# A change to a kernel

A Trainium2 kernel in raw Bass. Each change is traced through the code before it is run; then its result is given, and at the end why.

## The inputs

The reference program's inputs, by name, type and shape:

~~~text
L0_attn_query: float32 [1, 1024, 256]
L0_attn_kv_k: float32 [32, 128, 256]
L0_attn_kv_v: float32 [32, 128, 256]
L0_attn_Wq: float32 [256, 256]
L0_attn_Wo: float32 [256, 256]
L0_ffn_router_w: float32 [8, 256]
L0_ffn_w1: float32 [8, 256, 64]
L0_ffn_w2: float32 [8, 64, 256]
L0_ffn_w3: float32 [8, 256, 64]
L0_c: float32 [1, 256]
L0_wmod: float32 [256, 1536]
L1_attn_key: float32 [2, 256, 256]
L1_attn_value: float32 [2, 256, 256]
L1_attn_Wqkv: float32 [768, 256]
L1_attn_Wproj: float32 [256, 256]
L1_attn_bproj: float32 [256]
L1_ffn_ln1_w: float32 [256]
L1_ffn_ln2_w: float32 [256]
L1_ffn_wq: float32 [256, 2048]
L1_ffn_wk: float32 [256, 2048]
L1_ffn_wv: float32 [256, 2048]
L1_ffn_wo: float32 [2048, 256]
L1_ffn_gate_w: float32 [16, 256]
L1_ffn_eg_w: float32 [16, 176, 256]
L1_ffn_eu_w: float32 [16, 176, 256]
L1_ffn_ed_w: float32 [16, 256, 176]
L1_ffn_sg_w: float32 [352, 256]
L1_ffn_su_w: float32 [352, 256]
L1_ffn_sd_w: float32 [256, 352]
L1_c: float32 [1, 256]
L1_wmod: float32 [256, 1536]
~~~

## The kernel

This version passes the check below. Parts that the changes do not touch are left out, as marked.

~~~python
from contextlib import ExitStack
import numpy as np
import concourse.bass as bass
from concourse import mybir
F32 = mybir.dt.float32
BF16 = mybir.dt.bfloat16
F32R = mybir.dt.float32r
ALU = mybir.AluOpType
ACT = mybir.ActivationFunctionType
AX = mybir.AxisListType
P = 128
T = 1024
TT = T // P
D = 256
# ... lines 15 to 26 stand in the diff
        ctx.callback(self.end)
    def end(self):
        for s in self.cleared:
# ... lines 30 to 33 left out
    def sb(self, name, shape, dt=F32):
        return self.ctx.enter_context(self.nc.sbuf_tensor(f"{self.tag}_{name}", shape, dt))
    def sem(self, name):
        self.sems.append(self.nc.alloc_semaphore(name=f"{self.tag}_{name}"))
        return self.sems[-1]
    def block(self):
        return self.ctx.enter_context(self.nc.Block())
CLEARED = []
def head_groups(first, last):
    return [(c, max(first, 8 * c), min(last, 8 * c + 8)) for c in range(DC) if max(first, 8 * c) < min(last, 8 * c + 8)]
def load_sums(eng, o4, o_dram, first, last, loaded):
# ... lines 45 to 52 stand in the diff
    nch = nk // 1024
    bu = 2 * nb
    iters = H // nb
    ring = 3
# ... lines 57 to 69 stand in the diff
        o_out = sb("o_out", [P, 2, QH], F32)
        max_part = sb("max_part", [P, 2, 4, nch], F32)
        zeros = sb("zeros", [P, nkt * HD], F32)
# ... lines 73 to 82 stand in the diff
        s1_full = sem("s1_full")
        s1_free = sem("s1_free")
        neg_ready = sem("neg_ready")
# ... lines 86 to 94 left out
        block = room.block()
# ... lines 96 to 100 left out
        def round_of(last):
            work = []
            for u in range(bu):
                for s in range(steps):
                    nu, c = (u + 1, s + shift) if s + shift < steps else (u + 2, s + shift - steps)
                    if not (last and nu >= bu):
                        work.append((u * steps + s, nu, c))
            return work
        def first_pass(last):
            out = list(enumerate(ahead + round_of(last)))
            return out[:len(ahead)], out[len(ahead):]
        chunks_round = bu * steps
        def filling(j):
# ... lines 114 to 133 stand in the diff
                        sp.wait_ge(o_stored[half], 16 * (H - nb + 1))
                    load_sums(sp, o4, o_dram, 0, H - nb, o4_loaded)
                for u in range(bu):
                    b, half = u // 2, u % 2
                    sp.wait_ge(o_full, it * bu + (u + 1))
# ... lines 139 to 159 stand in the diff
                z = zeros[:, :].rearrange("p (k d) -> p k d", d=HD)
                pool.tensor_tensor(v_ext[:, b, :, 0:HD], v, z, ALU.add).then_inc(v_ready, 1)
            def split_max(n):
                pool.wait_ge(neg_ready, n + 1)
                pool.tensor_tensor(max_bf[:, :, 0], neg_max[:, :], zeros[:, 0:4], ALU.add).then_inc(max_steps, 1)
                pool.wait_ge(max_steps, n * 3 + 1)
                pool.tensor_tensor(max_rest[:, :], neg_max[:, :], max_bf[:, :, 0],
                                   ALU.subtract).then_inc(max_steps, 1)
                pool.wait_ge(max_steps, n * 3 + 2)
                pool.tensor_tensor(max_bf[:, :, 1], max_rest[:, :], zeros[:, 0:4], ALU.add).then_inc(max_steps, 1)
# ... lines 170 to 183 stand in the diff
                    elif u % 2 == 1 and not last:
                        pool.wait_ge(o_full, it * bu + (u - 1))
                        copy_v(u // 2 - 1, it + 2)
# ... lines 187 to 212 stand in the diff
            def turn_maxima(it, u):
# ... lines 214 to 221 stand in the diff
                pe.wait_ge(exp_done, it * (bu * nkt) + (u * nkt + group * (n + 1)))
                if n == 0:
                    if u > 0:
# ... lines 225 to 266 stand in the diff
        def _(dve):
            def first_pass_chunk(it, numbered):
                n, (_, u, c) = numbered
                dve.wait_ge(s1_full, it * chunks_round + (n + 1))
                dve.tensor_reduce(max_part[:, u % 2, c // nch, c % nch:c % nch + 1],
                                  psum[:, 2 * (n % 2):2 * (n % 2) + 2, :], AX.XY, ALU.max).then_inc(s1_free, 1)
                if c == steps - 1:
                    dve.wait_ge(s1_free, it * chunks_round + (n + 1))
                    dve.tensor_reduce(neg_max[:, :], max_part[:, u % 2, :, :], AX.X, ALU.max,
                                      negate=True).then_inc(neg_ready, 1)
            dve.memset(v_ext[:, :, :, :], 0.0).then_inc(v_const, 1)
            dve.wait_ge(v_const, 1)
            dve.memset(v_ext[:, :, :, HD:HD + 1], 1.0).then_inc(v_const, 1)
# ... lines 280 to 286 left out
        def _(act):
            def take_sums(it, u):
                half = u % 2
                act.wait_ge(pv_done, it * (bu * groups) + (u + 1) * groups)
                act.wait_ge(o_stored[half], it * (16 * nb) + 16 * (u // 2 + 1))
                act.activation(o_out[:, half, :], psum[:, 7, :], ACT.Copy).then_inc(o_full, 1)
# ... lines 293 to 300 stand in the diff
                    put_rows(it, u + 1)
                act.wait_ge(s2_full, it * (bu * nkt) + (p + 1))
                if p >= pring and p % group == 0:
                    act.wait_ge(pv_done, it * (bu * groups) + (p - pring) // group + 1)
# ... lines 305 to 331 stand in the diff
        @block.sync
# ... lines 333 to 346 stand in the diff
def load_all(eng, loads, loaded):
    for dst, src in loads:
# ... lines 349 to 356 stand in the diff
    c_den = r.sb("c_den", [P, 2 * DC])
    c_rec = r.sb("c_rec", [P, 2 * DC])
# ... lines 359 to 368 left out
    def _(act):
        act.wait_ge(c_loaded, 16)
        act.activation(c_exp[:, :], c_sb[:, :], ACT.Exp, scale=-1.0).then_inc(exp_ready, 1)
        act.wait_ge(id_loaded, 16)
        act.activation(ident_bf[:, :], ident[:, :], ACT.Copy).then_inc(id_cast, 1)
        act.wait_ge(id_cast, 1)
    @block.vector
    def _(dve):
        dve.memset(ones[:, :], 1.0).then_inc(ones_ready, 1)
        dve.wait_ge(exp_ready, 1)
        dve.tensor_scalar(c_den[:, :], c_exp[:, :], 1.0, None, ALU.add).then_inc(silu_steps, 1)
# ... lines 380 to 382 left out
        dve.tensor_tensor(c_silu[:, :], c_sb[:, :], c_rec[:, :], ALU.mult).then_inc(silu_steps, 1)
        dve.wait_ge(silu_steps, 3)
# ... lines 385 to 391 stand in the diff
        dve.tensor_copy(mod_col[:, :], psum[:, 6, 0:12]).then_inc(gate_steps, 1)
        dve.wait_ge(gate_steps, 1)
        for i, (_, v) in enumerate(cols):
            if v in (1, 4):
                dve.tensor_scalar(mod_col[:, 2 * i:2 * i + 2], mod_col[:, 2 * i:2 * i + 2], 1.0, None,
                                  ALU.add).then_inc(gate_steps, 1)
        dve.wait_ge(rows_full, 1)
        dve.tensor_copy(mod_row[:, :, :], psum[:, 0:6, 0:D]).then_inc(gate_steps, 1)
        dve.wait_ge(gate_steps, 5)
        g = mod_row[:, 0:4, :]
        dve.tensor_scalar(sign2[:, :, :], g, 0.0, 2.0, ALU.is_ge, ALU.mult).then_inc(gate_steps, 1)
        dve.scalar_tensor_tensor(size[:, :, :], g, -1.0, g, ALU.mult, ALU.max).then_inc(gate_steps, 1)
# ... lines 404 to 433 left out
def normalise(nc, psum, tag, x, ident, rms, scale_col, bias_col, h_t, h_bf=None, scale_row=None, bias_row=None,
              h_nat=None, loads=()):
    two = scale_row is not None
    with ExitStack() as ctx:
# ... lines 438 to 446 left out
        steps, var_ready, std_ready = r.sem("steps"), r.sem("var_ready"), r.sem("std_ready")
        xn_ready, turned, taken, cast = r.sem("xn_ready"), r.sem("turned"), r.sem("taken"), r.sem("cast")
        next_loaded = r.sem("next_loaded")
        block = r.block()
        @block.sync
        def _(sp):
            load_all(sp, loads, next_loaded)
        @block.vector
        def _(dve):
            done = [0]
            def step(ins, n=1):
# ... lines 458 to 481 left out
            src = x
            if two:
# ... lines 484 to 494 left out
                src = h_nat
# ... lines 496 to 504 left out
        def _(pe):
            for t in range(TT):
                pe.wait_ge(xn_ready, t + 1)
                for c in range(DC):
                    mm = pe.transpose(psum[:, 2 * c + t // 4, (t % 4) * P:(t % 4 + 1) * P],
                                      xn[:, t, c * P:(c + 1) * P], ident[:, :])
                mm.then_inc(turned, 1)
        @block.scalar
        def _(act):
# ... lines 514 to 516 left out
            for i in range(2):
                act.wait_ge(turned, 4 * i + 4)
                for c in range(DC):
                    act.activation(h_t[:, c, i * 512:(i + 1) * 512], psum[:, 2 * c + i, :], ACT.Identity,
# ... lines 521 to 560 stand in the diff
                mm.then_inc(full, 1)
            if v_out is not None:
                for t in range(TT):
                    if t >= 4:
                        pe.wait_ge(v_taken, t - 3)
                    for k in range(DC):
                        mm = pe.matmul(psum[:, t % 4, 0:D], h_t[:, k, t * P:(t + 1) * P], w[:, k, names - 1, :],
                                       start=(k == 0), stop=(k == DC - 1))
# ... lines 569 to 586 stand in the diff
                    act.activation(v_sb[:, :, t, :], psum[:, t % 4, 0:D].rearrange("p (h d) -> p h d", d=HD),
# ... lines 588 to 642 stand in the diff
        w = r.sb("w", [P, DC, D])
        den4 = r.sb("den4", [P, 4, P])
# ... lines 645 to 648 left out
        add = r.sb("add", [P, 2, 2 * D])
        bias = r.sb("bias", [P, D])
        o_loaded, first_steps = r.sem("o_loaded"), r.sem("first_steps")
        w_loaded, den_loaded, den_steps, den_ready = (r.sem(n) for n in ("w_loaded", "den_loaded", "den_steps", "den_ready"))
        den_stored, wide_loaded, o_steps, o_ready = (r.sem(n) for n in ("den_stored", "wide_loaded", "o_steps", "o_ready"))
        full, add_done, x_done, bias_loaded, bias_done = (r.sem(n) for n in ("full", "add_done", "x_done", "bias_loaded", "bias_done"))
        block = r.block()
        @block.sync
        def _(sp):
            for g in range(4):
                sp.dma_start(den4[:, g, :], o_dram[:, 32 * g + HD, :].rearrange("h (c n) -> h c n", n=P)).then_inc(den_loaded, 16)
            load_sums(sp, o4, o_dram, H - nb, H, o_loaded)
        @block.gpsimd
        def _(pool):
            for g in (1, 2, 3):
                if g > 1:
                    pool.wait_ge(first_steps, g - 1)
                pool.tensor_tensor(o[:, 0, :], o4[:, 0, 0, :] if g == 1 else o[:, 0, :], o4[:, 0, g, :], ALU.add).then_inc(first_steps, 1)
        @block.scalar
        def _(act):
            if bias_dram is not None:
                act.dma_start(bias[:, :], bias_dram.broadcast_to([P, D])).then_inc(bias_loaded, 16)
            act.dma_start(w[:, :, :], w_dram.rearrange("(c p) n -> p c n", p=P)).then_inc(w_loaded, 16)
            act.wait_ge(den_ready, 1)
            act.dma_start(den_dram.rearrange("h (c n) -> (h c) n", n=P), rec[:, :]).then_inc(den_stored, 16)
            act.wait_ge(den_stored, 16)
            for c in range(DC):
                act.dma_start(rec_wide[:, c, :], den_dram[8 * c:8 * c + 8, :].unsqueeze(1).broadcast_to([8, HD, T])).then_inc(wide_loaded, 16)
        @block.vector
        def _(dve):
# ... lines 679 to 700 left out
            for half in range(2):
                cut = slice(half * 512, (half + 1) * 512)
# ... lines 703 to 716 left out
        def _(pe):
            pe.wait_ge(w_loaded, 16)
            for t in range(TT):
                if t % 4 == 0:
                    pe.wait_ge(o_ready, DC * (t // 4 + 1))
                for c in range(DC):
                    mm = pe.matmul(psum[:, t // 2, (t % 2) * D:(t % 2 + 1) * D], o[:, c, t * P:(t + 1) * P],
                                   w[:, c, :], start=(c == 0), stop=(c == DC - 1))
                mm.then_inc(full, 1)
def route(nc, psum, tag, h_t, w, ident, n_exp, top, n_rows, cw_dram):
    with ExitStack() as ctx:
# ... lines 728 to 735 left out
        full, steps, less_ready, exp_ready = (r.sem(n) for n in ("full", "steps", "less_ready", "exp_ready"))
        cw_ready, turned, cw_steps, stored = (r.sem(n) for n in ("cw_ready", "turned", "cw_steps", "stored"))
        block = r.block()
        @block.sync
        def _(sp):
            sp.wait_ge(cw_steps, 3)
            sp.dma_start(cw_dram, cw_t[0:n_rows, :]).then_inc(stored, 16)
            sp.wait_ge(stored, 16)
        @block.tensor
        def _(pe):
            for t in range(TT):
                for k in range(DC):
                    mm = pe.matmul(psum[:, 0, t * n_exp:(t + 1) * n_exp], h_t[:, k, t * P:(t + 1) * P], w[:, k, :],
                                   start=(k == 0), stop=(k == DC - 1))
            mm.then_inc(full, 1)
            pe.wait_ge(cw_ready, 1)
            for t in range(TT):
                mm = pe.transpose(psum[0:n_exp, 1 + t // 4, (t % 4) * P:(t % 4 + 1) * P], e[:, t, :], ident[:, :])
            mm.then_inc(turned, 1)
        @block.scalar
        def _(act):
            act.wait_ge(less_ready, 1)
            act.activation(e[:, :, :], s[:, :, :], ACT.Exp).then_inc(exp_ready, 1)
# ... lines 759 to 805 left out
        add = r.sb("add", [P, 2, 2 * D])
        hw_hi, hw_lo = r.sem("hw_hi"), r.sem("hw_lo")
        cw_loaded, w_ready, w2_ready = (r.sem(n) for n in ("cw_loaded", "w_ready", "w2_ready"))
        full, x1_done, silu_done, x3_done, hid_done, hw_done = (r.sem(n) for n in ("full", "x1_done", "silu_done", "x3_done", "hid_done", "hw_done"))
        y_full, add_done, x_done = (r.sem(n) for n in ("y_full", "add_done", "x_done"))
        block = r.block()
        pieces = [(m, half) for half in range(2) for m in range(mt)]
        @block.sync
        def _(sp):
            for m in range(mt):
                for j in range(P // ff):
                    e = m * (P // ff) + j
                    sp.dma_start(cw[ff * j:ff * j + ff, m, :], cw_dram[e:e + 1, :].broadcast_to([ff, T])).then_inc(cw_loaded, 16)
# ... lines 819 to 859 left out
        def _(pool):
            for n, (m, half) in enumerate(pieces):
                cut = slice(half * 512, (half + 1) * 512)
                pool.wait_ge(hw_hi, n + 1)
                pool.tensor_tensor(hid_parts[:, 1, m, cut], hid_w[:, m, cut], hid_parts[:, 0, m, cut], ALU.subtract).then_inc(hw_lo, 1)
# ... lines 865 to 894 left out
FH, FD = 16, 128
EXPERTS, TOP, HIDDEN = 16, 6, 176
# ... lines 897 to 900 left out
FF_SCALE = 1.0 / float(np.sqrt(np.float32(FD)))
# ... lines 902 to 906 left out
    pieces = len(plan)
# ... lines 908 to 920 left out
        probs = r.sb("probs", [P, 2, T])
# ... lines 922 to 932 left out
        mask_loaded, const_ready = r.sem("mask_loaded"), r.sem("const_ready")
# ... lines 934 to 939 left out
        block = r.block()
# ... lines 941 to 998 left out
            def split(it, n, each, parts, par, src, size, loaded, hi, lo, used=None):
                if n >= 1:
                    pool.wait_ge(loaded, it * (16 * each) + 16 * n)
                if used:
                    pool.wait_ge(*used)
                pool.tensor_tensor(parts[:, par, 0, :], src[:, :], zero[:, :].broadcast_to([P, size]), ALU.add).then_inc(hi, 1)
                pool.wait_ge(hi, it * each + (n + 1))
                pool.tensor_tensor(parts[:, par, 1, :], src[:, :], parts[:, par, 0, :], ALU.subtract).then_inc(lo, 1)
# ... lines 1007 to 1205 left out
def experts_high(nc, psum, t_t, gu_in, dn_in, gu_dram, down_dram, cw_dram, ident, x2, gate, x, out_dram):
    n_pos = 2 * UT
    lag = 2
    head_pos = 4
    iters = (n_pos - head_pos) // 4
    with ExitStack() as ctx:
# ... lines 1212 to 1222 left out
        w_loaded = [r.sem(f"w_loaded{i}") for i in range(2)]
# ... lines 1224 to 1227 left out
        y_taken, y_turned, gated_done, x_done, stored = (r.sem(n) for n in ("y_taken", "y_turned", "gated_done", "x_done", "stored"))
        x2_added = r.sem("x2_added")
        block = r.block()
# ... lines 1231 to 1301 left out
        def _(act):
# ... lines 1303 to 1312 left out
            def position(it, k):
# ... lines 1314 to 1335 left out
        def _(pool):
            def split(it, n):
                par = n % 2
                pool.wait_ge(gu_hi, it * 2 + (n + 1))
                pool.tensor_tensor(gu[:, par, 1, :], gu_in[:, par, :], gu[:, par, 0, :], ALU.subtract).then_inc(gu_lo, 1)
                pool.wait_ge(dn_hi, it * 2 + (n + 1))
                pool.tensor_tensor(dn[:, par, 1, :], dn_in[:, par, :], dn[:, par, 0, :], ALU.subtract).then_inc(dn_lo, 1)
# ... lines 1343 to 1350 left out
        def _(dve):
            def position(it, k):
# ... lines 1353 to 1361 left out
            for half in range(2):
                for c in range(DC):
                    dve.wait_ge(t_hi, DC * half + c + 1)
                    cut = slice(half * 512, (half + 1) * 512)
# ... lines 1366 to 1375 left out
def adaln_two_layers(nc, i, out):
    CLEARED.clear()
    with ExitStack() as ctx:
        def sb(name, shape, dt=F32):
            return ctx.enter_context(nc.sbuf_tensor(name, shape, dt))
        def scratch(name, shape, dt=F32):
            return nc.dram_tensor(name, shape, dt, kind="Internal").ap()
        psum = ctx.enter_context(nc.psum_tensor("psum", [P, 8, 512], F32))
        x = sb("x", [P, TT, D])
        h_t = sb("h_t", [P, DC, T])
        ident = sb("ident", [P, P])
        ident_bf = sb("ident_bf", [P, P], BF16)
        mod_col = sb("mod_col", [P, 12])
# ... lines 1389 to 1398 stand in the diff
        den0 = scratch("den0", [H, T])
        den1 = scratch("den1", [H, T])
        cw0 = scratch("cw0", [8, T])
        cw1 = scratch("cw1", [EXPERTS + 2, T])
        ln_w = sb("ln_w", [P, 2 * DC])
# ... lines 1404 to 1422 stand in the diff
            w_up = part.enter_context(nc.sbuf_tensor("w_up", [P, 2, DC, 512], F32))
            w_down = part.enter_context(nc.sbuf_tensor("w_down", [P, 4, D], F32))
            normalise(nc, psum, "n1", x, ident, False, mod_col[:, 6:8], mod_col[:, 4:6], h_t, h_bf,
                      loads=[(w_router[:, :, :], chunks(i["router0"])),
                             (w_up[:, 0, :, :], chunks(i["w1"])), (w_up[:, 1, :, :], chunks(i["w3"])),
                             (w_down[:, :, :], chunks(i["w2"]))])
            route(nc, psum, "r0", h_t, w_router, ident, 8, 2, 8, cw0)
            experts_low(nc, psum, h_bf, w_up, w_down, cw0, gates[:, 1, :], x)
        with ExitStack() as part:
# ... lines 1432 to 1441 stand in the diff
            qk_in = part.enter_context(nc.sbuf_tensor("qk_in", [P, 2 * DC * FD], F32))
            wv_in = part.enter_context(nc.sbuf_tensor("wv_in", [P, 2 * DC * FD], F32))
            wo_in = part.enter_context(nc.sbuf_tensor("wo_in", [P, D], F32))
            normalise(nc, psum, "n3", x, ident, True, ln_w[:, 0:2], None, h_t, None, mod_row[:, 5, :], mod_row[:, 4, :], x2,
                      [(qk_in[:, :], i["wqk2"][0, :, :]), (wv_in[:, :], i["wv2"][0, :, :]), (wo_in[:, :], i["wo2"][0, :, :])])
            wide_attention(nc, psum, h_t, qk_in, wv_in, wo_in, i["wqk2"], i["wv2"], i["wo2"], i["mask"], ident, x2)
            gu_in = part.enter_context(nc.sbuf_tensor("gu_in", [P, 2, 2 * DC * P], F32))
            dn_in = part.enter_context(nc.sbuf_tensor("dn_in", [P, 2, D], F32))
            w_router = part.enter_context(nc.sbuf_tensor("w_router1", [P, DC, EXPERTS], F32))
            normalise(nc, psum, "n4", x2, ident, True, ln_w[:, 2:4], None, h_t,
                      loads=[(w_router[:, :, :], chunks(i["router1"])), (gu_in[:, 0, :], i["w_gu"][0]), (dn_in[:, 0, :], i["w_dn"][0])])
# ... lines 1453 to 1500 left out
~~~

## The check

Each version is built for the chip and then run in the instruction-level simulator with its race detector on. The run must end, and the outputs must be finite and agree with the reference within bounds. A version can fail by a data race, a semaphore race, a deadlock, NaN or inf, wrong values, a read of memory that it has not written, or a refusal by the build. The simulator fills memory that was never written with NaN and refuses most reads of bytes that still belong to an earlier tile. The race detector takes semaphore waits and drains, with what follows from them, as order. Queue order serves between TensorE's matmuls and transposes, except in the row-tile case below; on another engine it does not order a compute instruction's write after an earlier compute instruction's read, whatever the distance. It also counts as data races, when nothing orders them, two engines on one PSUM bank and 32-partition quadrant, reads included; two matmuls from different row tiles of one tiling mode into one bank and quadrant; and two Pool instructions in which different Q7 cores both read or both write the same 16 partitions, the cores being counted from each operand's start partition. A wait on an engine's compute instruction covers its earlier compute instructions. Most reads of SBUF or PSUM bytes last written under another tensor's name are refused, padding included.

## Change 1, to the kernel above

~~~diff
--- before.py
+++ after.py
@@ -15,12 +15,10 @@
 DC = D // P
 H = 16
 HD = 16
-NPROD = 6
-KROWS = NPROD * HD
-MROW = 96
-SROWS = MROW + 3
-PRODUCTS = [(0, 0, 0, 3), (48, 0, 1, 2), (80, 0, 2, 1)]
 QH = 512
+STRIP = 64
+MROWS = 3
+HIGH, LOW_K, LOW_Q = MROWS, 32, 48
 class Room:
     def __init__(self, nc, ctx, tag, cleared):
         self.nc, self.ctx, self.tag, self.cleared, self.sems = nc, ctx, tag, cleared, []
@@ -45,8 +43,9 @@
     for c, lo, hi in head_groups(first, last):
         for g in range(4):
             eng.dma_start(o4[HD * (lo - 8 * c):HD * (hi - 8 * c), c, g, :], o_dram[lo:hi, 32 * g:32 * g + HD, :]).then_inc(loaded, 16)
-def attention_core(nc, psum, ident_bf, tag, nkt, nb, k_parts, q_parts, v_dram, o_dram, o4):
+def attention_core(nc, psum, ident_bf, tag, nkt, nb, k_dram, q_dram, v_dram, o_dram, o4):
     nk = nkt * P
+    per_strip = nk // 2
     steps = nkt // 2
     shift = 3
     turn_at = nkt - 2
@@ -57,13 +56,13 @@
     group = 4
     pring = 2 * group
     groups = nkt // group
-    loads = 16 * 2 * len(PRODUCTS)
-    pe_head, act_head = 8, pring
+    lag = 2
     with ExitStack() as ctx:
         room = Room(nc, ctx, tag, CLEARED)
         sb, sem = room.sb, room.sem
-        k_rows = sb("k_rows", [P, nb, nk], BF16)
-        q_rows = sb("q_rows", [P, nb, T], BF16)
+        k_in = sb("k_in", [P, per_strip], F32)
+        k_rows = sb("k_rows", [P, nb, per_strip], F32R)
+        q_rows = sb("q_rows", [P, nb, T], F32R)
         v_in = sb("v_in", [P, nb, nkt * HD], F32)
         v_ext = sb("v_ext", [P, nb, nkt, 32], F32)
         probs = sb("probs", [P, pring, QH], F32)
@@ -73,10 +72,13 @@
         neg_max = sb("neg_max", [P, 4], F32)
         max_rest = sb("max_rest", [P, 4], F32)
         max_bf = sb("max_bf", [P, 4, 4], BF16)
-        kq_loaded = [sem(f"kq_loaded{b}") for b in range(nb)]
+        k_set = sem("k_set")
+        k_loaded = sem("k_loaded")
+        k_high = sem("k_high")
+        k_split = sem("k_split")
+        q_loaded = [sem(f"q_loaded{b}") for b in range(nb)]
         v_loaded = [sem(f"v_loaded{b}") for b in range(nb)]
         v_ready = sem("v_ready")
-        const_ready = sem("const_ready")
         zeros_ready = sem("zeros_ready")
         v_const = sem("v_const")
         rows_ready = sem("rows_ready")
@@ -114,20 +116,32 @@
             return j + (j >= turn_at)
         def bank_of(n):
             return 4 + n % ring
-        def load_k(eng, h, b):
-            for row, kp, qp, n in PRODUCTS:
-                eng.dma_start(k_rows[row:row + n * HD, b, :], k_parts[kp:kp + n, h, :, :]).then_inc(kq_loaded[b], 16)
-        def load_q(eng, h, b):
-            for row, kp, qp, n in PRODUCTS:
-                eng.dma_start(q_rows[row:row + n * HD, b, :],
-                              q_parts[qp:qp + 1, h, :, :].broadcast_to([n, HD, T])).then_inc(kq_loaded[b], 16)
+        def strip_of(j):
+            return slice(STRIP * (j % 2), STRIP * (j % 2) + STRIP)
         @block.sync
         def _(sp):
+            def load_k(h):
+                keys = k_dram[HD * h:HD * h + HD, :] if isinstance(h, int) else k_dram[bass.ds(h * HD, HD), :]
+                for n in range(2):
+                    part = keys[:, n * per_strip:(n + 1) * per_strip]
+                    at = STRIP * n
+                    sp.dma_start(k_in[at + HIGH:at + HIGH + HD, :], part).then_inc(k_loaded, 16)
+                    sp.dma_start(k_in[at + LOW_K:at + STRIP, :],
+                                 part.unsqueeze(0).broadcast_to([2, HD, per_strip])).then_inc(k_loaded, 16)
+            def load_q(h, b):
+                for n in range(2):
+                    sp.dma_start(q_rows[STRIP * n:STRIP * n + STRIP, b, :].bitcast(F32), q_dram[h, :, :]).then_inc(q_loaded[b], 16)
             def load_v(h, b):
                 sp.dma_start(v_in[:, b, :], v_dram[h, :, :]).then_inc(v_loaded[b], 16)
-            for b in range(nb):
-                load_k(sp, b, b)
+            load_q(0, 0)
+            sp.wait_ge(k_set, 3)
+            load_k(0)
+            load_v(0, 0)
+            for b in range(1, nb):
+                load_q(b, b)
                 load_v(b, b)
+                sp.wait_ge(k_split, 2 * b)
+                load_k(b)
             def body(it, last):
                 if last:
                     for half in range(2):
@@ -139,21 +153,33 @@
                     sp.dma_start(o_dram[it * nb + b, :, half * QH:(half + 1) * QH],
                                  o_out[:, half, :]).then_inc(o_stored[half], 16)
                     if half == 1 and not last:
-                        load_k(sp, it * nb + (b + nb), b)
-                        load_q(sp, it * nb + (b + nb), b)
+                        load_q(it * nb + (b + nb), b)
                         load_v(it * nb + (b + nb), b)
+                        sp.wait_ge(k_split, it * (2 * nb) + 2 * (b + nb))
+                        load_k(it * nb + (b + nb))
             rounds(sp, body)
             for half in range(2):
                 sp.wait_ge(o_stored[half], 16 * (H + 1))
             sp.wait_ge(o4_loaded, 16 * 4 * len(head_groups(0, H - nb)))
         @block.gpsimd
         def _(pool):
-            pool.memset(k_rows[MROW:SROWS, :, :], 1.0).then_inc(const_ready, 1)
-            pool.wait_ge(const_ready, 1)
+            pool.memset(k_in[:, :], 0.0).then_inc(k_set, 1)
+            pool.wait_ge(k_set, 1)
+            for n in range(2):
+                pool.memset(k_in[STRIP * n:STRIP * n + MROWS, :], 1.0).then_inc(k_set, 1)
+            pool.wait_ge(k_set, 3)
             pool.memset(zeros[:, :], 0.0).then_inc(zeros_ready, 1)
             pool.wait_ge(zeros_ready, 1)
             pool.sem_inc(o_stored[0], 16)
             pool.sem_inc(o_stored[1], 16)
+            def split_keys(it, n, b):
+                pool.wait_ge(k_loaded, it * (64 * nb) + 64 * (n + 1))
+                pool.tensor_tensor(k_rows[:, b, :], k_in[:, :], zeros[:, 0:1].broadcast_to([P, per_strip]), ALU.add).then_inc(k_high, 1)
+                pool.wait_ge(k_high, it * nb + (n + 1))
+                for s in range(2):
+                    low = slice(STRIP * s + LOW_K, STRIP * s + LOW_K + HD)
+                    pool.tensor_tensor(k_rows[low, b, :], k_in[low, :], k_rows[low, b, :], ALU.subtract).then_inc(k_split, 1)
+                pool.wait_ge(k_split, it * (2 * nb) + 2 * (n + 1))
             def copy_v(b, n):
                 pool.wait_ge(v_loaded[b], n * 16)
                 v = v_in[:, b, :].rearrange("p (k d) -> p k d", d=HD)
@@ -170,14 +196,21 @@
                 pool.wait_ge(max_steps, n * 3 + 3)
                 pool.tensor_tensor(max_bf[:, :, 2], max_rest[:, :], max_bf[:, :, 1],
                                    ALU.subtract).then_inc(max_ready, 1)
+            pool.wait_ge(v_const, 2)
+            split_keys(0, 0, 0)
+            copy_v(0, 1)
+            split_keys(0, 1, 1)
+            for b in range(1, nb - 1):
+                copy_v(b, 1)
             split_max(0)
-            pool.wait_ge(v_const, 2)
-            for b in range(nb - 1):
-                copy_v(b, 1)
             def body(it, last):
                 for u in range(bu):
                     if not (last and u == bu - 1):
                         split_max(it * bu + (u + 1))
+                    if u % 2 == 0:
+                        n = u // 2 + nb - lag
+                        if not (last and n >= nb):
+                            split_keys(it, n, n % nb)
                     if u == 1:
                         pool.wait_ge(o_full, it * bu + 1)
                         copy_v(nb - 1, it + 1)
@@ -187,26 +220,27 @@
             rounds(pool, body)
         @block.tensor
         def _(pe):
-            def first_pass_chunk(it, numbered):
+            def first_wait(it, numbered):
                 n, (_, u, c) = numbered
                 if n >= 2:
                     pe.wait_ge(s1_free, it * chunks_round + (n - 1))
+                if c == 0 and u % 2 == 0:
+                    b = (u // 2) % nb
+                    pe.wait_ge(q_loaded[b], it * 32 + (u // 2 // nb + 1) * 32)
+                    pe.wait_ge(k_split, it * (2 * nb) + 2 * (u // 2 + 1))
+            def first_half(numbered, s):
+                n, (_, u, c) = numbered
                 b, half, qt, ch = (u // 2) % nb, u % 2, c // nch, c % nch
-                if c == 0 and half == 0:
-                    pe.wait_ge(kq_loaded[b], it * loads + (u // 2 // nb + 1) * loads)
-                q0 = half * QH + qt * P
-                for j in range(2):
-                    k0 = ch * 1024 + j * 512
-                    mm = pe.matmul(psum[:, 2 * (n % 2) + j, :], q_rows[0:KROWS, b, q0:q0 + P],
-                                   k_rows[0:KROWS, b, k0:k0 + 512], start=True, stop=True)
-                mm.then_inc(s1_full, 1)
+                q0, k0 = half * QH + qt * P, ch * 512
+                return pe.matmul(psum[:, 2 * (n % 2) + s, :], q_rows[strip_of(s), b, q0:q0 + P],
+                                 k_rows[strip_of(s), b, k0:k0 + 512], start=True, stop=True)
             def bank_free(it, u, n):
                 if n < ring:
                     u, n = u - 1, n + nkt + 1
                 if u < 0:
                     return
                 if n - ring == turn_at:
-                    pe.wait_ge(rows_ready, it * bu + (u + 2))
+                    pe.wait_ge(rows_ready, it * (2 * bu) + 2 * (u + 2))
                 else:
                     j = n - ring - (n - ring > turn_at)
                     pe.wait_ge(exp_done, it * (bu * nkt) + (u * nkt + j + 1))
@@ -214,8 +248,9 @@
                 bank_free(it, u - 1, turn_at)
                 pe.wait_ge(max_ready, it * bu + (u + 1))
                 for t in range(4):
-                    mm = pe.matmul(psum[MROW:SROWS, bank_of(turn_at), t * P:(t + 1) * P], max_bf[:, t, 0:3],
-                                   ident_bf[:, :], start=True, stop=True)
+                    for s in range(2):
+                        mm = pe.matmul(psum[STRIP * s:STRIP * s + MROWS, bank_of(turn_at), t * P:(t + 1) * P], max_bf[:, t, 0:MROWS],
+                                       ident_bf[:, :], start=True, stop=True)
                 mm.then_inc(turned, 1)
             def pv_group(it, u, n):
                 b = (u // 2) % nb
@@ -225,42 +260,65 @@
                         pe.wait_ge(o_full, it * bu + u)
                     pe.wait_ge(v_ready, it * nb + (u // 2 + 1))
                 for j in range(group * n, group * (n + 1)):
-                    g = j % 4
-                    mm = pe.matmul(psum[32 * g:32 * g + 32, 7, :], v_ext[:, b, j, :], probs[:, j % pring, :],
+                    g, block_at = j % 4, (j % 2) * (nkt // 2) + j // 2
+                    mm = pe.matmul(psum[32 * g:32 * g + 32, 7, :], v_ext[:, b, block_at, :], probs[:, j % pring, :],
                                    start=(j < 4), stop=(j >= nkt - 4))
                 mm.then_inc(pv_done, 1)
-            def second_chunk(it, u, j):
-                b, half = (u // 2) % nb, u % 2
+            def second_wait(it, u, j):
                 bank_free(it, u, filling(j))
                 if j == 0:
-                    pe.wait_ge(rows_ready, it * bu + (u + 1))
-                pe.matmul(psum[:, bank_of(filling(j)), :], k_rows[0:SROWS, b, j * P:(j + 1) * P],
-                          q_rows[0:SROWS, b, half * QH:(half + 1) * QH],
+                    pe.wait_ge(rows_ready, it * (2 * bu) + 2 * (u + 1))
+            def second_chunk(u, j):
+                b, half = (u // 2) % nb, u % 2
+                k0 = (j // 2) * P
+                pe.matmul(psum[:, bank_of(filling(j)), :], k_rows[strip_of(j), b, k0:k0 + P],
+                          q_rows[strip_of(j), b, half * QH:(half + 1) * QH],
                           start=True, stop=True).then_inc(s2_full, 1)
-            def position(it, p, last):
-                u, j = p // nkt, p % nkt
-                if j % 2 == 0:
-                    for numbered in first_pass(last)[1]:
-                        step, shifted = numbered[1][0], p // 2
-                        if step == shifted or step + bu * steps == shifted:
-                            first_pass_chunk(it + (step != shifted), numbered)
-                if j == turn_at and not (last and u == bu - 1):
+            def first_at(it, step, last):
+                for numbered in first_pass(last)[1]:
+                    at = numbered[1][0]
+                    if at == step:
+                        return it, numbered
+                    if at + bu * steps == step:
+                        return it + 1, numbered
+                return None
+            def slot(it, p, last):
+                u, g = p // groups, p % groups
+                j = group * g
+                one, two = first_at(it, 2 * p, last), first_at(it, 2 * p + 1, last)
+                if one:
+                    first_wait(*one)
+                    first_half(one[1], 0)
+                    first_half(one[1], 1).then_inc(s1_full, 1)
+                second_wait(it, u, j)
+                second_wait(it, u, j + 1)
+                second_chunk(u, j)
+                second_chunk(u, j + 1)
+                if g == groups - 1 and not (last and u == bu - 1):
                     turn_maxima(it, u + 1)
-                second_chunk(it, u, j)
-                if j % group == group - 1:
-                    if j >= 2 * group - 1:
-                        pv_group(it, u, j // group - 1)
-                    elif u > 0:
-                        pv_group(it, u - 1, groups - 1)
+                second_wait(it, u, j + 2)
+                if two:
+                    first_wait(*two)
+                second_chunk(u, j + 2)
+                if two:
+                    first_half(two[1], 1)
+                    first_half(two[1], 0).then_inc(s1_full, 1)
+                second_wait(it, u, j + 3)
+                second_chunk(u, j + 3)
+                if g > 0:
+                    pv_group(it, u, g - 1)
+                elif u > 0:
+                    pv_group(it, u - 1, groups - 1)
             for numbered in first_pass(False)[0]:
-                first_pass_chunk(0, numbered)
+                first_wait(0, numbered)
+                first_half(numbered, 0)
+                first_half(numbered, 1).then_inc(s1_full, 1)
             turn_maxima(0, 0)
-            pe.wait_ge(const_ready, 1)
-            for p in range(pe_head):
-                position(0, p, False)
+            for p in range(2):
+                slot(0, p, False)
             def body(it, last):
-                for p in range(pe_head, bu * nkt + (0 if last else pe_head)):
-                    position(it, p, last)
+                for p in range(2, bu * groups + (0 if last else 2)):
+                    slot(it, p, last)
             rounds(pe, body)
             pv_group(iters - 1, bu - 1, groups - 1)
         @block.vector
@@ -293,8 +351,10 @@
             def put_rows(it, u):
                 b, half = (u // 2) % nb, u % 2
                 act.wait_ge(turned, it * bu + (u + 1))
-                act.activation(q_rows[MROW:SROWS, b, half * QH:(half + 1) * QH], psum[MROW:SROWS, bank_of(turn_at), :],
-                               ACT.Copy).then_inc(rows_ready, 1)
+                for s in range(2):
+                    at = slice(STRIP * s, STRIP * s + MROWS)
+                    act.activation(q_rows[at, b, half * QH:(half + 1) * QH], psum[at, bank_of(turn_at), :],
+                                   ACT.Copy).then_inc(rows_ready, 1)
             def position(it, p, last):
                 u, j = p // nkt, p % nkt
                 if j == turn_at and not (last and u == bu - 1):
@@ -305,27 +365,21 @@
                 act.activation(probs[:, j % pring, :], psum[:, bank_of(filling(j)), :], ACT.Exp).then_inc(exp_done, 1)
                 if j == group and u > 0:
                     take_sums(it, u - 1)
-            for b in range(nb):
-                load_q(act, b, b)
             put_rows(0, 0)
-            for p in range(act_head):
+            for p in range(pring):
                 position(0, p, False)
             def body(it, last):
-                for p in range(act_head, bu * nkt + (0 if last else act_head)):
+                for p in range(pring, bu * nkt + (0 if last else pring)):
                     position(it, p, last)
             rounds(act, body)
             take_sums(iters - 1, bu - 1)
 LN_EPS = 1e-5
 RMS_EPS = 1e-6
-def setup(nc, psum, c_dram, wmod_dram, ident_dram, ident, ident_bf, mod_col, mod_row, gates, x_dram, x, k_dram,
-          k_parts, parts, parts_stored, extra_dram, extra):
+def setup(nc, psum, c_dram, wmod_dram, ident_dram, ident, ident_bf, mod_col, mod_row, gates, x_dram, x, extra_dram, extra):
     with ExitStack() as ctx:
         r = Room(nc, ctx, "setup", CLEARED)
-        nch, w = parts.shape[2], parts.shape[3]
-        k_in = r.sb("k_in", [P, nch, w])
         c_sb = r.sb("c", [P, 2 * DC])
         wmod = r.sb("wmod", [P, 2, DC, 6 * D])
-        k_loaded = [r.sem(f"k_loaded{i}") for i in range(nch)]
         c_loaded, x_loaded, id_loaded = r.sem("c_loaded"), r.sem("x_loaded"), r.sem("id_loaded")
         w_loaded = [r.sem(f"w_loaded{i}") for i in range(2)]
         block = r.block()
@@ -333,14 +387,11 @@
         def _(sp):
             sp.dma_start(c_sb[:, :], c_dram).then_inc(c_loaded, 16)
             sp.dma_start(ident[:, :], ident_dram).then_inc(id_loaded, 16)
-            for n in range(nch):
-                sp.dma_start(k_in[:, n, :], key_chunk(k_dram, n, w)).then_inc(k_loaded[n], 16)
-                if n < 2:
-                    sp.dma_start(wmod[:, n, :, :], wmod_dram[n].rearrange("(c p) n -> p c n", p=P)).then_inc(w_loaded[n], 16)
+            for n in range(2):
+                sp.dma_start(wmod[:, n, :, :], wmod_dram[n].rearrange("(c p) n -> p c n", p=P)).then_inc(w_loaded[n], 16)
             sp.dma_start(x[:, :, :], x_dram.rearrange("(t p) d -> p t d", p=P)).then_inc(x_loaded, 16)
             sp.dma_start(extra, extra_dram).then_inc(x_loaded, 16)
-        modulation(r, block, psum, c_sb, c_loaded, wmod, w_loaded, ident, id_loaded, ident_bf, mod_col, mod_row, gates,
-                   lambda: split_keys(r, block, k_in, k_loaded, parts, k_parts, parts_stored))
+        modulation(r, block, psum, c_sb, c_loaded, wmod, w_loaded, ident, id_loaded, ident_bf, mod_col, mod_row, gates)
         @block.scalar
         def _(act):
             act.wait_ge(x_loaded, 32)
@@ -349,8 +400,7 @@
         eng.dma_start(dst, src).then_inc(loaded, 16)
     if loads:
         eng.wait_ge(loaded, 16 * len(loads))
-def modulation(r, block, psum, c_sb, c_loaded, wmod, w_loaded, ident, id_loaded, ident_bf, mod_col, mod_row, gates,
-               split):
+def modulation(r, block, psum, c_sb, c_loaded, wmod, w_loaded, ident, id_loaded, ident_bf, mod_col, mod_row, gates):
     cols = [(0, 0), (0, 1), (0, 3), (0, 4), (1, 0), (1, 1)]
     rows = [(0, 2), (0, 5), (1, 2), (1, 5), (1, 3), (1, 4)]
     c_exp = r.sb("c_exp", [P, 2 * DC])
@@ -385,7 +435,6 @@
         dve.wait_ge(ones_ready, 1)
         for i in range(2 * DC):
             dve.tensor_scalar(c_wide[:, i, :], ones[:, :], c_silu[:, i:i + 1], None, ALU.mult).then_inc(wide_ready, 1)
-    split()
     @block.vector
     def _(dve):
         dve.wait_ge(cols_full, 1)
@@ -521,40 +570,47 @@
                                    scale=scale_col[:, c:c + 1],
                                    bias=bias_col[:, c:c + 1] if bias_col is not None else 0.0).then_inc(taken, 1)
             act.wait_ge(taken, 4)
-def project(nc, psum, tag, h_t, w, names, parts_out, v_out, *under_way):
-    n_split = len(parts_out)
+def project(nc, psum, tag, h_t, w, names, q_out, k_out=None, v_out=None):
     with ExitStack() as ctx:
         r = Room(nc, ctx, tag, CLEARED)
-        parts = r.sb("parts", [P, n_split, 3, DC, T], BF16)
-        rest = r.sb("rest", [P, n_split, DC, T])
+        q_high = r.sb("q_high", [P, DC, T], F32R)
+        q_low = r.sb("q_low", [P, DC, T], F32R)
+        none = r.sb("none", [P, T])
+        k_sb = r.sb("k", [P, DC, T]) if k_out is not None else None
         v_sb = r.sb("v", [P, H, TT, HD]) if v_out is not None else None
-        full, hi_done, rest_done = r.sem("full"), r.sem("hi_done"), r.sem("rest_done")
-        mid_done, lo_done, v_full, v_taken = r.sem("mid_done"), r.sem("lo_done"), r.sem("v_full"), r.sem("v_taken")
-        stored = r.sem("stored")
+        full, high_done, low_done, k_taken = r.sem("full"), r.sem("high_done"), r.sem("low_done"), r.sem("k_taken")
+        v_full, v_taken, none_set, stored = r.sem("v_full"), r.sem("v_taken"), r.sem("none_set"), r.sem("stored")
         block = r.block()
-        pieces = [(i, c, half) for i in range(n_split) for c in range(DC) for half in range(2)]
+        pieces = [(i, c, half) for i in range(1 if k_out is None else 2) for c in range(DC) for half in range(2)]
+        @block.gpsimd
+        def _(pool):
+            pool.memset(none[:, :], 0.0).then_inc(none_set, 1)
         @block.sync
         def _(sp):
-            for n, (i, c, half) in enumerate(pieces):
-                if half == 1:
-                    sp.wait_ge(hi_done, n + 1)
-                    sp.wait_ge(mid_done, n + 1)
-                    sp.wait_ge(lo_done, n + 1)
-                    for part in range(3):
-                        dst = parts_out[i][part].rearrange("h d n -> (h d) n")[c * P:(c + 1) * P, :]
-                        sp.dma_start(dst, parts[:, i, part, c, :]).then_inc(stored, 16)
+            heads = P // HD
+            sp.wait_ge(none_set, 1)
+            for c in range(DC):
+                for lo, hi in ((0, HIGH), (HIGH + HD, LOW_K)):
+                    sp.dma_start(q_out[heads * c:heads * (c + 1), lo:hi, :], none[0:heads * (hi - lo), :]).then_inc(stored, 16)
+            for c in range(DC):
+                sp.wait_ge(high_done, 2 * c + 2)
+                sp.wait_ge(low_done, 2 * c + 2)
+                for at, src in ((HIGH, q_high), (LOW_K, q_high), (LOW_Q, q_low)):
+                    sp.dma_start(q_out[heads * c:heads * (c + 1), at:at + HD, :], src[:, c, :].bitcast(F32)).then_inc(stored, 16)
+            if k_out is not None:
+                for c in range(DC):
+                    sp.wait_ge(k_taken, 2 * c + 2)
+                    sp.dma_start(k_out[c * P:(c + 1) * P, :], k_sb[:, c, :]).then_inc(stored, 16)
             if v_out is not None:
                 sp.wait_ge(v_taken, TT)
                 sp.dma_start(v_out.rearrange("h p n -> p h n"),
                              v_sb[:, :, :, :].rearrange("p h t d -> p h (t d)")).then_inc(stored, 16)
-            sp.wait_ge(stored, 16 * (3 * DC * n_split + (v_out is not None)))
-            if under_way:
-                sp.wait_ge(*under_way)
+            sp.wait_ge(stored, 16 * (5 * DC + (DC if k_out is not None else 0) + (v_out is not None)))
         @block.tensor
         def _(pe):
             for n, (i, c, half) in enumerate(pieces):
-                if n >= 4:
-                    pe.wait_ge(rest_done, n - 3)
+                if 4 <= n < 8:
+                    pe.wait_ge(low_done, n - 3)
                 for k in range(DC):
                     mm = pe.matmul(psum[:, 4 + n % 4, :], w[:, k, i, c * P:(c + 1) * P],
                                    h_t[:, k, half * 512:(half + 1) * 512], start=(k == 0), stop=(k == DC - 1))
@@ -569,18 +625,13 @@
                     mm.then_inc(v_full, 1)
         @block.scalar
         def _(act):
-            def middle(n):
-                i, c, half = pieces[n]
-                act.wait_ge(rest_done, n + 1)
-                act.activation(parts[:, i, 1, c, half * 512:(half + 1) * 512],
-                               rest[:, i, c, half * 512:(half + 1) * 512], ACT.Copy).then_inc(mid_done, 1)
             for n, (i, c, half) in enumerate(pieces):
+                cut = slice(half * 512, (half + 1) * 512)
                 act.wait_ge(full, n + 1)
-                act.activation(parts[:, i, 0, c, half * 512:(half + 1) * 512], psum[:, 4 + n % 4, :], ACT.Copy,
-                               scale=0.25 if i == 0 else 1.0).then_inc(hi_done, 1)
-                if n:
-                    middle(n - 1)
-            middle(len(pieces) - 1)
+                if i == 0:
+                    act.activation(q_high[:, c, cut], psum[:, 4 + n % 4, :], ACT.Copy, scale=0.25).then_inc(high_done, 1)
+                else:
+                    act.activation(k_sb[:, c, cut], psum[:, 4 + n % 4, :], ACT.Copy).then_inc(k_taken, 1)
             if v_out is not None:
                 for t in range(TT):
                     act.wait_ge(v_full, t + 1)
@@ -588,55 +639,13 @@
                                    ACT.Copy).then_inc(v_taken, 1)
         @block.vector
         def _(dve):
-            def low(n):
-                i, c, half = pieces[n]
-                s = slice(half * 512, (half + 1) * 512)
-                dve.wait_ge(mid_done, n + 1)
-                dve.tensor_tensor(parts[:, i, 2, c, s], rest[:, i, c, s], parts[:, i, 1, c, s],
-                                  ALU.subtract).then_inc(lo_done, 1)
             for n, (i, c, half) in enumerate(pieces):
-                s = slice(half * 512, (half + 1) * 512)
-                dve.wait_ge(hi_done, n + 1)
-                dve.scalar_tensor_tensor(rest[:, i, c, s], psum[:, 4 + n % 4, :], 0.25 if i == 0 else 1.0,
-                                         parts[:, i, 0, c, s], ALU.mult, ALU.subtract).then_inc(rest_done, 1)
-                if n:
-                    low(n - 1)
-            low(len(pieces) - 1)
-def key_chunk(ap, n, w):
-    per = ap.shape[-1] // w
-    return ap[(n // per) * P:(n // per + 1) * P, (n % per) * w:(n % per + 1) * w]
-def split_keys(r, block, k_in, loaded, parts, parts_out, stored):
-    nch, w = k_in.shape[1], k_in.shape[2]
-    rest = r.sb("rest", [P, nch, w])
-    hi_done, rest_done, mid_done, lo_done = (r.sem(n) for n in ("hi_done", "rest_done", "mid_done", "lo_done"))
-    @block.sync
-    def _(sp):
-        for n in range(nch):
-            for part, s in ((0, hi_done), (1, mid_done), (2, lo_done)):
-                sp.wait_ge(s, n + 1)
-                sp.dma_start(key_chunk(parts_out[part].rearrange("h d n -> (h d) n"), n, w),
-                             parts[:, part, n, :]).then_inc(stored, 16)
-    @block.scalar
-    def _(act):
-        def middle(n):
-            act.wait_ge(rest_done, n + 1)
-            act.activation(parts[:, 1, n, :], rest[:, n, :], ACT.Copy).then_inc(mid_done, 1)
-        for n in range(nch):
-            act.wait_ge(loaded[n], 16)
-            act.activation(parts[:, 0, n, :], k_in[:, n, :], ACT.Copy).then_inc(hi_done, 1)
-            if n:
-                middle(n - 1)
-        middle(nch - 1)
-    @block.vector
-    def _(dve):
-        for n in range(nch):
-            dve.wait_ge(hi_done, n + 1)
-            dve.tensor_tensor(rest[:, n, :], k_in[:, n, :], parts[:, 0, n, :], ALU.subtract).then_inc(rest_done, 1)
-    @block.gpsimd
-    def _(pool):
-        for n in range(nch):
-            pool.wait_ge(mid_done, n + 1)
-            pool.tensor_tensor(parts[:, 2, n, :], rest[:, n, :], parts[:, 1, n, :], ALU.subtract).then_inc(lo_done, 1)
+                if i > 0:
+                    continue
+                cut = slice(half * 512, (half + 1) * 512)
+                dve.wait_ge(high_done, n + 1)
+                dve.scalar_tensor_tensor(q_low[:, c, cut], psum[:, 4 + n % 4, :], 0.25, q_high[:, c, cut],
+                                         ALU.mult, ALU.subtract).then_inc(low_done, 1)
 def merge_heads(nc, psum, tag, nb, o4, o_dram, den_dram, w_dram, gate, x, bias_dram=None):
     with ExitStack() as ctx:
         r = Room(nc, ctx, tag, CLEARED)
@@ -1389,10 +1398,9 @@
         mod_row = sb("mod_row", [P, 6, D])
         gates = sb("gates", [P, 4, D])
         nk0 = 4096
-        k0_parts = scratch("k0_parts", [3, H, HD, nk0], BF16)
-        q0_parts = scratch("q0_parts", [3, H, HD, T], BF16)
-        k1_parts = scratch("k1_parts", [3, H, HD, T], BF16)
-        q1_parts = scratch("q1_parts", [3, H, HD, T], BF16)
+        q0 = scratch("q0", [H, STRIP, T])
+        q1 = scratch("q1", [H, STRIP, T])
+        k1 = scratch("k1", [D, T])
         v1 = scratch("v1", [H, P, TT * HD])
         o0 = scratch("o0", [H, P, T])
         o1 = scratch("o1", [H, P, T])
@@ -1404,19 +1412,16 @@
         def chunks(src):
             return src.rearrange("(c p) n -> p c n", p=P)
         with ExitStack() as part:
-            keys = Room(nc, part, "keys", CLEARED)
-            key_parts = keys.sb("parts", [P, 3, 4, DC * nk0 // 4], BF16)
-            keys_stored = keys.sem("stored")
             setup(nc, psum, i["c"], i["wmod"], i["ident"], ident, ident_bf, mod_col, mod_row, gates, i["x"], x,
-                  i["k0"], k0_parts, key_parts, keys_stored, i["ln_w"], ln_w[:, :])
+                  i["ln_w"], ln_w[:, :])
             wq = part.enter_context(nc.sbuf_tensor("wq", [P, DC, 1, D], F32))
             normalise(nc, psum, "n0", x, ident, False, mod_col[:, 2:4], mod_col[:, 0:2], h_t,
                       loads=[(wq[:, :, 0, :], chunks(i["wq0"]))])
-            project(nc, psum, "p0", h_t, wq, 1, [q0_parts], None, keys_stored, 16 * 3 * 4)
+            project(nc, psum, "p0", h_t, wq, 1, q0)
         with ExitStack() as part:
             o4 = part.enter_context(nc.sbuf_tensor("o4_0", [P, DC, 4, T], F32))
-            attention_core(nc, psum, ident_bf, "a0", nk0 // P, 2, k0_parts, q0_parts, i["v0"], o0, o4)
-            merge_heads(nc, psum, "m0", 2, o4, o0, den0, i["wo0"], gates[:, 0, :], x)
+            attention_core(nc, psum, ident_bf, "a0", nk0 // P, 4, i["k0"], q0, i["v0"], o0, o4)
+            merge_heads(nc, psum, "m0", 4, o4, o0, den0, i["wo0"], gates[:, 0, :], x)
         with ExitStack() as part:
             h_bf = part.enter_context(nc.sbuf_tensor("h_bf", [P, DC, T], BF16))
             w_router = part.enter_context(nc.sbuf_tensor("w_router0", [P, DC, 8], F32))
@@ -1432,10 +1437,10 @@
             wqkv = part.enter_context(nc.sbuf_tensor("wqkv", [P, DC, 3, D], F32))
             normalise(nc, psum, "n2", x, ident, False, mod_col[:, 10:12], mod_col[:, 8:10], h_t,
                       loads=[(wqkv[:, :, :, :].rearrange("p c i n -> p c (i n)"), chunks(i["wqkv1"]))])
-            project(nc, psum, "p1", h_t, wqkv, 3, [q1_parts, k1_parts], v1)
+            project(nc, psum, "p1", h_t, wqkv, 3, q1, k1, v1)
         with ExitStack() as part:
             o4 = part.enter_context(nc.sbuf_tensor("o4_1", [P, DC, 4, T], F32))
-            attention_core(nc, psum, ident_bf, "a1", T // P, 4, k1_parts, q1_parts, v1, o1, o4)
+            attention_core(nc, psum, ident_bf, "a1", T // P, 4, k1, q1, v1, o1, o4)
             merge_heads(nc, psum, "m1", 4, o4, o1, den1, i["wproj1"], gates[:, 2, :], x, i["bproj"])
         with ExitStack() as part:
             x2 = part.enter_context(nc.sbuf_tensor("x2", [P, TT, D], F32))
~~~

### Trace

1. Hunks in order.
- Constants: 64-row strips; rows 0-2 maxima, 3-18 high, 32-47 and 48-63 low parts.
- `attention_core`: new `k_in`; F32R `k_rows` and `q_rows`; semaphores `k_set`, `k_loaded`, `k_high`, `k_split`, `q_loaded`.
- Sync: loads q per strip, k through `k_in`.
- Pool: `k_in` memsets, `split_keys`.
- PE: `position` becomes `slot`; matmuls by strip; `rows_ready` counts two per unit; maxima go to partitions 0 and 64.
- ACT: `put_rows` writes twice; its `load_q` calls go.
- `setup` and `modulation`: key splitting removed.
- `project`: rewritten around `q_high`, `q_low`, `none`, `k_sb`.
- Top level: new scratch tensors; a0 uses nb = 4.

2. Layout. `k_in[at + HIGH:...]` fills 3-18 and the two-copy broadcast fills 32-63; rows 0-2 are ones and 19-31 zero. After `split_keys`, 32-47 hold k minus its rounded value and 48-63 the rounded value. q has high at 3-18 and 32-47, low at 48-63. The product is kh·qh + kl·qh + kh·ql; only kl·ql is dropped. Rows 0-2 of q are stored zeros until `put_rows`, so the first pass gets no maximum term. Three bf16 pieces times ones restore it later.

3. Key order. For a0, per_strip = 2048 and nch = 4, so `ch * 512` ends at 2048. Chunk j = 31 takes strip 1 at 15·128, key block 31; `block_at` = 16 + 15 = 31. For j = 2, strip 0, block 1, and `block_at` = 1. V matches.

4. Who writes q scratch? `none[0:24]` and `none[0:104]` cover rows 0-2 and 19-31 for eight heads; three stores cover the others. Reshaping 8×16 rows against 128 partitions is what `load_sums` already does. Stores per c are 2 + 3, so 5·DC, plus DC for k and one for v; the final wait agrees.

5. `project` banks. p0 has four pieces and needs no reuse. In p1, n = 4..7 wait `low_done` ≥ 1..4, and DVE reads the bank only after `high_done`, so both readers are finished. k pieces are read once, by ACT. V uses banks 0-3. Closed.

6. Pool cores. Does the low subtraction, whose operands start at 32 and 96, clash with the full add, in which core 2 serves partition 32? The Trainium skill's GPSIMD page says consecutive Pool instructions are no barrier between cores. `pool.wait_ge(k_high, it * nb + (n + 1))` stands before it and `pool.wait_ge(k_split, ...)` after it. The memsets at 0 and 64 follow `k_set` 1, and `k_set` 3 follows them. The two low instructions touch different partitions. Closed.

7. Reuse of `k_in`. Load of head b waits `k_split` 2b, meaning heads 0..b-1 are split; the split waits 64(n+1), four DMAs of 16. Only one load is in flight, so the count is unambiguous. `k_rows[:, b]` is overwritten only after `k_loaded`, whose load followed `o_full` of the second unit of the old head, hence after its last matmuls.

8. Deadlock at the start. Sync: q0, k0, v0; q1, v1, wait 2, k1; q2, v2, wait 4, k2; q3, v3, wait 6, k3. Pool: split 0, copy 0, split 1, copy 1, copy 2, `split_max(0)`; then u = 0: `split_max(1)`, split head 2. PE needs heads 0 and 1 before that point, both split. v2 is issued before wait 4. No cycle.

9. Middle and last trips. At absolute unit w (even) Pool splits head w/2 + 2. Head h is therefore split at 2h-4, loaded after unit 2h-7, and first read in PE unit 2h-2. Sync's wait for head h-1 is met at Pool unit 2h-6. ACT can still run `take_sums(2h-5)` because the store of unit 2h-7 is already issued. On the last trip n = 2, 3 give heads 14, 15; n ≥ 4 is skipped. V copies wait on loads issued ahead of each k wait. Closed.

10. PE ring. Are hoisted waits circular? For j = 0, `second_wait(j + 1)` needs the exp of chunk nkt-2 of the previous unit, already issued. In the last slot, j+2 has filling nkt-1 and needs exp nkt-4; j+3 needs exp nkt-3, both issued earlier in that slot. The filling after the turned bank waits `2 * (u + 2)` on `rows_ready`, both ACT copies. PV of group G-1 ends slot G, before slot G+1 needs the probs freed by it. Closed.

11. Row tiles. The first pass sends strip s to bank 2·(n%2)+s, so each bank keeps one strip between `s1_free` waits. Ring banks alternate strips, but each refill follows `exp_done` or `rows_ready`. Swapping the halves in `two` puts the increment on the last matmul, and by the TensorE page matmuls complete in program order. Transposed maxima use the full 128 rows and separate quadrants 0 and 2, and each matmul is a whole group (`start=True, stop=True`), so `start=True` clears nothing live.

12. Slot numbering. steps = 2·groups (16 and 8; 4 and 2), so slot p covers steps 2p and 2p+1. The two head slots equal the old eight positions. In a1, `turn_maxima` now precedes the step-3 chunk, which belongs to unit u+2; unit u+1 finished at step 0.

13. `put_rows` against readers. First-pass reads of that half reach ACT through `s1_full`, `neg_ready`, `max_ready`, `turned`. The next DMA into that buffer follows `o_full`. `max_bf` reuse is ordered because chunks ending unit u+1 follow the turn of u on PE.

14. Legality and space. Engine starts are 0, 32, 64, 96. a0 holds about 102 KiB plus 32 for `o4` and some tens persistent, far below 208. F32R operands filled by a DMA through `bitcast(F32)` carry values rounded in `project`; the Trainium skill does not say whether a builder objects. `rounds` and `Room.end` are partly left out.

15. No fault was found. The riskiest access is Pool overwriting `k_rows[:, b]` while PE may read it, closed by `pool.wait_ge(k_loaded, ...)` behind sync's `o_full` wait. The forecast is a pass, with a build refusal over F32R as the leftover risk.

Verdict before the run: it passes the check (chance of passing: 75 in 100).

### Result

The version passed the check. It also gave the right result on a Trainium2 chip.

## Why change 1 passed

A near version failed with a data race:

~~~text
RaceCondition: Serialization hazard (Pool instruction with Q7 core 0 writing SBUF partitions 64-79 then Pool instruction with Q7 core 4 writing SBUF partitions 64-79): the earlier instruction is Pool instruction #8 and engine Pool is only synchronized with Pool instructions through #6 when the current instruction issues; two Q7 cores both reading, or both writing, the same 16 SBUF partitions at the same time can corrupt data and hang the Pool engine (seen on trn2 hardware). Make the Pool engine wait for the earlier instruction's completion before it issues the current one.
Earlier instruction:
[cut]
~~~

From that version to this one:

~~~diff
--- before.py
+++ after.py
@@ -168,4 +168,5 @@
             for n in range(2):
                 pool.memset(k_in[STRIP * n:STRIP * n + MROWS, :], 1.0).then_inc(k_set, 1)
+            pool.wait_ge(k_set, 3)
             pool.memset(zeros[:, :], 0.0).then_inc(zeros_ready, 1)
             pool.wait_ge(zeros_ready, 1)
@@ -179,4 +180,5 @@
                     low = slice(STRIP * s + LOW_K, STRIP * s + LOW_K + HD)
                     pool.tensor_tensor(k_rows[low, b, :], k_in[low, :], k_rows[low, b, :], ALU.subtract).then_inc(k_split, 1)
+                pool.wait_ge(k_split, it * (2 * nb) + 2 * (n + 1))
             def copy_v(b, n):
                 pool.wait_ge(v_loaded[b], n * 16)
~~~

The easiest place to break is Pool's start-up. `pool.memset(k_in[STRIP * n:STRIP * n + MROWS, :], 1.0)` with n = 1 starts at partition 64, so core 0 writes there. The next memset, `zeros[:, :]`, starts at 0, so core 4 serves 64 to 79. Two different cores then write one 16-partition group, though the two tensors share no byte. `pool.wait_ge(k_set, 3)` between them (one increment from the full memset, two from the strips) makes Pool wait for both strip memsets.

The near version lacks that line. Its message fits exactly: core 0, then core 4, writing 64-79, with Pool synchronised only through #6 and the earlier instruction #8. Likely #6 is the full memset behind `pool.wait_ge(k_set, 1)`, #7 and #8 the strip memsets, and the later one the `zeros` memset; the printed part of the message does not name the pair. The strip at 0 is harmless, since core 0 serves it in both instructions.

The deciding rule comes from the check and the message: cores count from the operand's start partition. The GPSIMD page of the Trainium skill says that consecutive Pool instructions are no barrier between cores. No chip run of the near version is shown.

The trace in hindsight. Step 6 decided it: it took up the Q7 cores and placed the `k_set` 3 wait after the memsets at 0 and 64. It did not spell out that the following `zeros` memset puts core 4 on partitions 64-79, the pair that the near version's message fits. Step 15 ranked the `k_rows` overwrite as riskiest, which is also ordered by the lines quoted there.

Recounted and agreeing: 24 and 104 zero rows, 64 per key load, split at unit 2h-4 and load after 2h-7, heads 14 and 15 last, 102 KiB.

The pass settles step 14's doubt about F32R operands filled through `bitcast(F32)`: in this kernel, where a DMA from Internal scratch fills them, the build accepts them, and the chip result was right. Step 14 left `rounds` and `Room.end` open as partly unprinted.

To carry over. When a change adds Pool instructions whose operands start at a partition other than 0, count the Q7 cores from each start and check that a completion wait or an explicit drain stands before the next Pool instruction that puts another core on the same 16 partitions, both reading or both writing, even when the tensors differ.
